# A change to a kernel

A Trainium2 kernel in raw Bass for eight cores. Each change is traced through the code before it is run; then its result is given, and at the end why.

## The inputs

The reference program's inputs, by name, type and shape, before any split over the cores:

~~~text
x: float32 [2, 512, 512]
ctx_2048: float32 [2, 1024, 512]
pos_BxS2: int32 [2, 1024]
itok_BxS_4096_4607: int32 [2, 512]
L0_xattn_Wq: float32 [2048, 512]
L0_xattn_Wk: float32 [512, 512]
L0_xattn_Wv: float32 [512, 512]
L0_xattn_Wo: float32 [512, 2048]
L0_xattn_q_norm_w: float32 [128]
L0_xattn_k_norm_w: float32 [128]
L0_ffn_gate_w: float32 [8, 512]
L0_ffn_w1: float32 [8, 352, 512]
L0_ffn_w2: float32 [8, 512, 352]
L0_ffn_w3: float32 [8, 352, 512]
L0_ffn_sw1: float32 [352, 512]
L0_ffn_sw2: float32 [512, 352]
L0_ffn_sw3: float32 [352, 512]
L0_ffn_expert_bias: float32 [8]
~~~

## The kernel

This version passes the check below. Parts that the changes do not touch are left out, as marked.

~~~python
from contextlib import ExitStack
import numpy as np
from concourse import mybir
F32, F32R, BF16, I32 = mybir.dt.float32, mybir.dt.float32r, mybir.dt.bfloat16, mybir.dt.int32
ACT, ALU, AX = mybir.ActivationFunctionType, mybir.AluOpType, mybir.AxisListType
CORES = 8
P = 128
B, S, D = 2, 512, 512
CTX = 1024
H, KVH, HD = 16, 4, 128
REP = H // KVH
DC = D // P
XB, CB = S // P, CTX // P
KT = XB + CB
# ... lines 15 to 21 left out
E, TOP_K, F = 8, 2, 352
NF = -(-F // P)
FP = NF * P
# ... lines 25 to 29 left out
SLOT = {i: (2 if i in (OWN, LAST) else i % 2 if i < OWN else (i - 1) % 2) for i in range(KT)}
# ... lines 31 to 41 left out
FIRST_MAXIMA = [((0, 4), (h, h + 1)) for h in range(REP)] + [((4, 8), (h, h + 1)) for h in range(REP)] + [
    (tiles, heads) for tiles in ((8, 10), (10, KT)) for heads in ((0, 2), (2, 4))]
NMAX = KC * REP
assert len(FIRST_MAXIMA) == NMAX
X_FREE = 8
MAXIMA_IN = (2, 2, 1, 2, 0, 1, 2, 2)
MAXIMA = {kt: tuple(range(sum(MAXIMA_IN[:kt]), sum(MAXIMA_IN[:kt + 1]))) for kt in range(KT)}
STEPS = KVH * KT
RING = 3
ANGLE_PARTS = (slice(0, 2), slice(2, 6), slice(6, KT))
# ... lines 52 to 58 stand in the diff
    left, parts = 2 * np.pi, []
    for _ in range(3):
        e = np.floor(np.log2(left)) - 7
        part = np.floor(left / 2.0 ** e) * 2.0 ** e
        parts.append(float(part))
        left -= part
# ... lines 65 to 74 left out
    g, kt = divmod(s, KT)
    return (KT - 1) * g + max(kt, 1)
def build(nc, x, ctxt, pos, wk, wv, wq, wo, normw, inv_freq, ident, wexp, sw13, sw2, gate, expert_bias, before, out):
    with ExitStack() as top:
        def sem(name):
            return top.enter_context(nc.semaphore(name))
        def sb(name, shape, dt=F32):
            return top.enter_context(nc.sbuf_tensor(name, shape, dt))
        def overlaid(name, shape):
            with nc.sbuf_tensor(name + "_plain", shape, F32) as plain:
                pass
            with nc.sbuf_tensor(name + "_16", shape[:-1] + [2 * shape[-1]], BF16) as short:
# ... lines 87 to 93 left out
        xres = sb("xres", [P, D])
        idt = sb("idt", [P, P])
        ones = sb("ones", [P, P])
        minus = sb("minus", [P, P], F32R)
        gatew = sb("gatew", [P, DC, E])
        ebias = sb("ebias", [P, E])
        earlier = sb("earlier", [P, E, E])
        mhalf = sb("mhalf", [P, REP])
        posi = sb("posi", [P, KT], I32)
        posf = sb("posf", [P, KT])
        invf = sb("invf", [P, HALF])
        stats = sb("stats", [P, XB + len(HALVES), 6])
        mv = sb("mv", [P, XB + 1, 2])
        vare = sb("vare", [P, XB + 1])
        rstd = sb("rstd", [P, XB + 1])
        ss = sb("ss", [P, 2, REP])
        sse = sb("sse", [P, 2, REP])
# ... lines 111 to 117 stand in the diff
        tied = sb("tied", [P, E, E])
        rank = sb("rank", [P, E])
        weight = sb("weight", [P, E])
        warm = sb("warm", [P, 1])
        WORK = 22400
        work_plain, work, work_16 = overlaid("work", [P, WORK])
        def part(at, n, dt=F32):
            if dt == BF16:
                return work_16[:, 2 * at:2 * (at + n)]
            return (work if dt == F32R else work_plain)[:, at:at + n]
        W = DC * 512
        wkv = part(0, 4 * W, F32R).rearrange("p (k j c d) -> p k j c d", k=2, j=2, c=DC)
        wqs = part(4 * W, 2 * W, F32R).rearrange("p (j c d) -> p j c d", j=2, c=DC)
        at = 6 * W
# ... lines 132 to 157 left out
        at = 0
        p = part(at, RING * 512).rearrange("p (j k) -> p j k", j=RING)
        at += RING * 512
        ph = part(at, RING * 512, F32R).rearrange("p (j k) -> p j k", j=RING)
        at += RING * 512
        pl = part(at, RING * 512, F32R).rearrange("p (j k) -> p j k", j=RING)
        at += RING * 512
        wos = part(at, 2 * REP * D).rearrange("p (j h d) -> p j h d", j=2, h=REP)
        sw2_high = part(at, NF * D, F32R).rearrange("p (f d) -> p f d", f=NF)
        at += 2 * REP * D
        diagm = part(at, 2 * 512, F32R).rearrange("p (j k) -> p j k", j=2)
        xt_split = diagm.rearrange("p j (c k) -> p j c k", c=DC)
        at += 1024
        acc = part(at, 2 * 512).rearrange("p (j k) -> p j k", j=2)
        hs_split = part(at, 2 * FP, F32R).rearrange("p (j k) -> p j k", j=2)
# ... lines 173 to 181 stand in the diff
        kv_places = kv_16[:, :, :].rearrange("p g k -> p (g k)")
        W_OUT = REP * D
        wo_split = kv[:, 0, 0:2 * W_OUT].rearrange("p (j h d) -> p j h d", j=2, h=REP)
        experts = [part(at + e * W_EXP // 2, W_EXP // 2, BF16) for e in range(2)] + [
# ... lines 186 to 188 left out
        sws, sw_low = [part(at, 2 * DC * FP, dt).rearrange("p (k c f) -> p k c f", k=2, c=DC) for dt in (F32, F32R)]
        sw_high = q[:, :, :, :].rearrange("p g j k -> p (g j k)")[:, 0:2 * DC * FP]\
            .rearrange("p (k c f) -> p k c f", k=2, c=DC)
        assert 2 * DC * FP <= (KVH - 1) * 2 * REP * P
        at += 2 * DC * FP
        sw2s, sw2_low = [part(at, NF * D, dt).rearrange("p (f d) -> p f d", f=NF) for dt in (F32, F32R)]
        at += NF * D
        on_high = part(at, REP * P, F32R)
        at += REP * P
        assert at <= WORK
        at = 0
# ... lines 200 to 214 left out
        banks = top.enter_context(nc.psum_tensor("banks", [P, 8, 512], F32))
        ps_p, ps_t, ps_x = [banks[:, j] for j in (0, 1, 4, 5)], [banks[:, j] for j in (2, 3)], banks[:, 6]
        ps_s, ps_acc, ps_o, ps_gr, ps_m = [banks[:, j] for j in range(RING)], banks[:, 3], banks[:, 4], banks[:, 5], \
            [banks[:, j] for j in (6, 7)]
        ps_sums = [ps_gr] * (KVH - 1) + [ps_acc]
# ... lines 220 to 223 left out
        const_loaded, nw_loaded, small_loaded = sem("const_loaded"), sem("nw_loaded"), sem("small_loaded")
        idt_loaded = sem("idt_loaded")
        wk_loaded = [sem(f"wk_loaded{c}") for c in range(DC)]
        wv_loaded = [sem(f"wv_loaded{c}") for c in range(DC)]
        wq_loaded = [sem(f"wq_loaded{j}") for j in range(2)]
        c_loaded = [sem(f"c_loaded{j}") for j in range(2)]
        x_loaded = [sem(f"x_loaded{j}") for j in range(XB)]
        wo_loaded = [sem(f"wo_loaded{j}") for j in range(2)]
        sw_loaded = sem("sw_loaded")
        expert_loaded = [sem(f"expert_loaded{e}") for e in range(E)]
        stored = sem("stored")
        pos_f, ang_step, half_ready, sin_ready, sin_squared, cos_ready = (
            sem("pos_f"), sem("ang_step"), sem("half_ready"), sem("sin_ready"), sem("sin_squared"), sem("cos_ready"))
        made, nw_rot, tabs_done = sem("made"), sem("nw_rot"), sem("tabs_done")
        w_high, w_low, st_high, st_low = sem("w_high"), sem("w_low"), sem("st_high"), sem("st_low")
        wv_low = [sem(f"wv_low{j}") for j in range(2)]
        wq_low = [sem(f"wq_low{j}") for j in range(2)]
        stat_done, mv_done, vare_done, rstd_done = sem("stat_done"), sem("mv_done"), sem("vare_done"), sem("rstd_done")
        xn_done, x_turned = sem("xn_done"), sem("x_turned")
        unit_mm, v_mm = sem("unit_mm"), sem("v_mm")
        kn_copied, squared, rms_eps, rms_done = sem("kn_copied"), sem("squared"), sem("rms_eps"), sem("rms_done")
        direct_done, rot_done, rope_done = sem("direct_done"), sem("rot_done"), sem("rope_done")
        unit_turned, k_high, k_low, v_high, v_low = (
# ... lines 247 to 261 stand in the diff
        xe_done, up_mm, silu_done, h_done, down_mm, y_added = (
            sem("xe_done"), sem("up_mm"), sem("silu_done"), sem("h_done"), sem("down_mm"), sem("y_added"))
        def per_head(ap):
            return ap.rearrange("p (h d) -> p h d", d=HD)
        def tile_of(kind, i):
            if kind == "k":
                cols = slice(i * P, (i + 1) * P)
                return kh[:, :, cols], kl[:, :, cols]
            return per_head(q[:, i, 0]), per_head(q[:, i, 1])
        def diagonal(eng, dst, values, n):
            return eng.tensor_tensor(
                dst, idt[:, :].rearrange("p (h k) -> p h k", h=1).broadcast_to([P, n, P]),
                values.rearrange("p (h k) -> p h k", k=1).broadcast_to([P, n, P]), ALU.mult)
        def out_weights_low(eng, g, h):
            eng.wait_ge(wo_high_done, REP * g + h + 1)
            eng.tensor_tensor(wo_split[:, 1, h], wos[:, g % 2, h], wo_split[:, 0, h].bitcast(F32), ALU.subtract)\
                .then_inc(wo_low_done, 1)
        def sw_piece(n):
# ... lines 280 to 288 stand in the diff
            return ps_p[PROJ.index((kind, i)) % len(ps_p)]
        def table(kind, i):
            return tabs[:, 2 if kind == "q" else i % 2]
        def tables_made(kind, i):
            return OWN + 2 if kind == "q" else i + 1 + (i > OWN)
        with nc.Block() as block:
            @block.sync
            def _(sp):
# ... lines 297 to 300 left out
                def load_wq(g):
                    if g < 2:
                        for done, pieces in ((w_low, DC),) if g == 0 else ((wv_low[0], DC // 2), (wv_low[1], DC // 2)):
                            sp.wait_ge(done, pieces)
                    else:
                        for done in wq_low:
                            sp.wait_ge(done, DC // 2 * (g - 1))
# ... lines 308 to 317 left out
                sp.dma_start(xres[:, :], x[:, 0]).then_inc(x_loaded[0], 16)
# ... lines 319 to 338 left out
                for g in range(2):
                    sp.dma_start(wos[:, g], wo[g]).then_inc(wo_loaded[g], 16)
# ... lines 341 to 345 left out
                for g in range(2, KVH):
                    sp.wait_ge(wo_low_done, REP * (g - 1))
                    sp.dma_start(wos[:, g % 2], wo[g]).then_inc(wo_loaded[g % 2], 16)
                for j, cols in enumerate(HALVES):
                    sp.wait_ge(y_added, j + 2)
                    sp.dma_start(out[:, cols], xres[:, cols]).then_inc(stored, 16)
                sp.wait_ge(stored, 16 * len(HALVES))
            @block.tensor
            def _(pe):
                def project(kind, i, first=0, last=DC):
# ... lines 356 to 368 left out
                    high, low = st[:, SLOT[tile], 0], st[:, SLOT[tile], 1]
# ... lines 370 to 378 left out
                    for c in range(first, last):
                        mm = pe.matmul(ps, low[:, c], weights[:, 0, c], start=False, stop=(c == DC - 1))
                    if last == DC:
                        mm.then_inc(v_mm if kind == "v" else unit_mm, 1)
                def first_keys():
                    ps, weights = bank("k", 0), wkv[:, 0]
                    high, low = st[:, SLOT[0], 0], st[:, SLOT[0], 1]
# ... lines 386 to 390 left out
                    for c in range(DC):
                        pe.matmul(ps, low[:, c], weights[:, 0, c], start=False, stop=False)
                        pe.wait_ge(w_low, c + 1)
                        mm = pe.matmul(ps, high[:, c], weights[:, 1, c], start=False, stop=(c == DC - 1))
                    mm.then_inc(unit_mm, 1)
                def turn(kind, i):
# ... lines 397 to 402 left out
                    for h in range(REP):
                        cols = slice(h * P, (h + 1) * P)
                        mm = pe.transpose(ps_t[u % 2][:, cols], kr[:, u % 2, cols], idt[:, :])
                    mm.then_inc(unit_turned, 1)
                def turn_x(m):
# ... lines 408 to 412 left out
                    for c in range(DC):
                        cols = slice(c * P, (c + 1) * P)
                        mm = pe.transpose(ps_x[:, cols], xring[:, m % 2, cols], idt[:, :])
                    mm.then_inc(x_turned, 1)
                def maxima(g, k):
# ... lines 418 to 425 left out
                    for h in range(*heads):
                        at = (h - heads[0]) * n
                        mm = pe.matmul(ps_m[max_bank(j)][:, at:at + n], q[:, g, 0, h * P:(h + 1) * P],
                                       kh[:, g, first * P:last * P], start=True, stop=True)
                    mm.then_inc(max_mm, 1)
# ... lines 431 to 446 left out
                def shift(s):
                    g = s // KT
                    pe.wait_ge(diagm_done, g + 1)
                    pe.matmul(ps_s[s % RING], minus[:, :], diagm[:, g % 2], start=False, stop=True).then_inc(s_mm, 1)
                def values(s):
                    g, kt = divmod(s, KT)
                    keys = slice(kt * P, (kt + 1) * P)
                    if kt == 0:
                        if g:
                            pe.wait_ge(o_copied, g)
                        else:
                            pe.wait_ge(v_low, KT - 1)
                    elif s == KT - 1:
# ... lines 460 to 462 left out
                    pe.matmul(ps_o, vl[:, g, keys], ph[:, s % RING], start=False, stop=False)
                    pe.wait_ge(pl_done, s + 1)
                    pe.matmul(ps_o, vh[:, g, keys], pl[:, s % RING], start=False, stop=(kt == KT - 1)).then_inc(pv_mm, 1)
# ... lines 466 to 472 stand in the diff
                    mm.then_inc(sums_mm, 1)
                def last_sums():
                    pe.wait_ge(p_done, STEPS)
                    for h in range(REP):
                        cols = slice(h * P, (h + 1) * P)
# ... lines 478 to 497 stand in the diff
                    for h, cols, ps in LAST_OUT:
                        pe.wait_ge(o_copied, g + h + 1)
# ... lines 500 to 506 stand in the diff
                                  .broadcast_to([P, 4, P]), start=True, stop=True)
                pe.wait_ge(made, 3)
                idle(ps_p[-1], WARM_UP)
                first_keys()
                for step, *what in (
# ... lines 512 to 531 left out
                for s in range(STEPS):
# ... lines 533 to 536 left out
                    if g + 1 < KVH and s:
# ... lines 538 to 540 left out
                        last_sums()
                    values(s)
                    if s == STEPS - 3:
                        sums(g)
# ... lines 545 to 555 stand in the diff
                    pe.wait_ge(xn_done, XB + j + 1)
                    for c in range(j * DC // 2, (j + 1) * DC // 2):
                        at = c * P - HALVES[j].start
                        mm = pe.transpose(ps_xt[j][:, at:at + P], xn2[:, c * P:(c + 1) * P], idt[:, :])
                    mm.then_inc(xt_turned, 1)
                idle(ps_o, KEEP_WARM_COPY)
                pe.wait_ge(small_loaded, 48)
                for c in range(DC):
                    pe.wait_ge(xt_copied, c * len(HALVES) // DC + 1)
                    mm = pe.matmul(ps_gate[:, 0:E], xt[:, c], gatew[:, c], start=(c == 0), stop=(c == DC - 1))
                mm.then_inc(gated, 1)
                def up(r, weights, moving):
                    if r >= 2:
                        pe.wait_ge(h_done, r - 1)
                    for k in range(2):
                        ps = (ps_1, ps_3)[k][r % 2]
                        for f in range(NF):
                            cols = slice(f * P, (f + 1) * P)
                            for c in range(DC):
                                mm = pe.matmul(ps[:, cols], weights[:, k, c, cols], moving[:, c],
                                               start=(c == 0), stop=(c == DC - 1))
                    mm.then_inc(up_mm, 1)
                def shared_up(k, chunks):
                    pe.wait_ge(sw_low_done, SW_PIECES)
                    ps = (ps_1, ps_3)[k][0][:, 0:FP]
                    for c in chunks:
                        pe.wait_ge(xt_low_done, c * len(HALVES) // DC + 1)
                        pe.matmul(ps, xt_split[:, 0, c], sw_high[:, k, c], start=(c == 0), stop=False)
                        pe.matmul(ps, xt_split[:, 0, c], sw_low[:, k, c], start=False, stop=False)
                        mm = pe.matmul(ps, xt_split[:, 1, c], sw_high[:, k, c], start=False, stop=(c == DC - 1))
                    if (k, c) == (1, DC - 1):
                        mm.then_inc(up_mm, 1)
                def turn_hidden():
                    pe.wait_ge(h_done, 1)
                    for f in range(NF):
                        cols = slice(f * P, (f + 1) * P)
                        mm = pe.transpose(ps_h[:, cols], hs[:, cols], idt[:, :])
                    mm.then_inc(hs_turned, 1)
                def shared_down():
                    pe.wait_ge(hs_low_done, 1)
                    for f in range(NF):
# ... lines 597 to 599 left out
                        mm = pe.matmul(ps_y, hs_split[:, 1, cols], sw2_high[:, f], start=False, stop=(f == NF - 1))
                    mm.then_inc(down_mm, 1)
                def down(r, hidden, weights):
                    pe.wait_ge(h_done, r + 1)
                    last = r == E
                    for cols, ps in zip(HALVES, ps_last) if last else ((slice(0, D), ps_y),):
                        for f in range(NF):
                            mm = pe.matmul(ps[:, 0:cols.stop - cols.start], hidden[:, f * P:(f + 1) * P],
                                           weights[:, f, cols], start=(f == 0 and (r == 1 or last)),
                                           stop=(f == NF - 1 and last))
                        mm.then_inc(down_mm, 1)
# ... lines 611 to 633 left out
            def _(act):
                def copy(dst, src):
                    return act.activation(dst, src, ACT.Copy)
                def high(i):
                    if i == LAST:
                        act.wait_ge(unit_mm, UNIT["q", KVH - 1] + 1)
# ... lines 640 to 650 left out
                def key_weights_high(c):
                    act.wait_ge(wk_loaded[c], 16)
                    copy(wkv[:, 0, 0, c], wraw[0][:, c]).then_inc(w_high, 1)
                def value_weights_high(c):
                    act.wait_ge(wv_loaded[c], 16)
                    copy(wkv[:, 1, 0, c], wraw[1][:, c]).then_inc(w_high, 1)
                def query_weights_high(g, c):
# ... lines 658 to 660 left out
                    copy(wqs[:, 0, c], wraw[g % 2][:, c]).then_inc(w_high, 1)
# ... lines 662 to 687 left out
                def value_high(i):
                    act.wait_ge(v_mm, i + 1)
                    if i == CB:
                        for done in wq_low:
                            act.wait_ge(done, DC // 2 * (KVH - 1))
                    copy(vh[:, :, i * P:(i + 1) * P], per_head(bank("v", i))).then_inc(v_high, 1)
                def turned_high(kind, i):
# ... lines 695 to 701 left out
                    copy(tile_of(kind, i)[0], per_head(ps_t[u % 2])).then_inc(k_high, 1)
# ... lines 703 to 729 left out
                ):
                    step(*what)
                act.wait_ge(made, 3)
                act.activation(warm[:, :], ones[:, 0:1], ACT.Exp)
                for s in range(STEPS):
                    g, kt = divmod(s, KT)
                    act.wait_ge(s_mm, s + 1)
                    if s >= RING:
                        act.wait_ge(pl_done, s - RING + 1)
                        act.wait_ge(acc_done, used_count(s - RING))
                    act.activation(p[:, s % RING], ps_s[s % RING], ACT.Exp, scale=SCALE).then_inc(p_done, 1)
# ... lines 741 to 769 stand in the diff
                for j in range(len(HALVES)):
                    act.wait_ge(xt_turned, j + 1)
                    copy(xt[:, j * DC // 2:(j + 1) * DC // 2], ps_xt[j][:, 0:D // 2].rearrange("p (c k) -> p c k", k=P))\
                        .then_inc(xt_copied, 1)
                for j in range(len(HALVES)):
                    copy(xt_split[:, 0, j * DC // 2:(j + 1) * DC // 2],
# ... lines 776 to 778 left out
                act.activation(warm[:, :], ones[:, 0:1], ACT.Silu)
                for r in range(1 + E):
# ... lines 781 to 783 left out
                    act.activation(sil[:, r % 2], ps_1[r % 2][:, 0:FP], ACT.Silu).then_inc(silu_done, 1)
                    if r == 3:
                        act.wait_ge(hs_turned, 1)
                        copy(hs_split[:, 0], ps_h[:, 0:FP]).then_inc(hs_high_done, 1)
            @block.gpsimd
            def _(pool):
                def rsqrt(m):
                    pool.wait_ge(mv_done, m + 1)
                    pool.tensor_scalar(vare[:, m:m + 1], mv[:, m, 1:2], LN_EPS, None, ALU.add).then_inc(vare_done, 1)
# ... lines 793 to 812 left out
                def rms(kind, i):
# ... lines 814 to 817 left out
                    pool.tensor_scalar(sse[:, u % 2], ss[:, u % 2], RMS_EPS, None, ALU.add).then_inc(rms_eps, 1)
# ... lines 819 to 840 left out
                pool.memset(ones[:, :], 1.0).then_inc(made, 1)
                pool.wait_ge(made, 2)
                pool.tensor_scalar(minus[:, :], ones[:, :], -1.0, None, ALU.mult).then_inc(made, 1)
                pool.wait_ge(nw_loaded, 16)
                pool.tensor_scalar(nw[:, :, 1, 0:HALF], nw[:, :, 0, HALF:HD], -1.0, None, ALU.mult).then_inc(nw_rot, 1)
# ... lines 846 to 861 left out
                ):
                    step(*what)
# ... lines 864 to 870 left out
                for s in range(STEPS):
                    g, kt = divmod(s, KT)
                    pool.wait_ge(ph_done, s + 1)
                    if s >= RING:
# ... lines 875 to 882 stand in the diff
                            if EXPERT_AFTER[e] == g - 1:
                                load_expert(e)
                rsqrt(XB)
            @block.vector
            def _(dve):
                def angles(k, first, last):
# ... lines 889 to 896 left out
                    for step in range(first, last):
                        if step or k:
                            dve.wait_ge(ang_step, ANGLE_STEPS * k + step)
                        if step == 0:
                            done = dve.tensor_tensor(
                                a, posf[:, tiles].rearrange("p (t a) -> p t a", a=1).broadcast_to(shape),
                                invf[:, :].rearrange("p (a d) -> p a d", a=1).broadcast_to(shape), ALU.mult)
                        elif step == 1:
                            done = dve.tensor_scalar(whole, a, 1 / (2 * np.pi), round_up, ALU.mult, ALU.add)
                        elif step == 2:
                            done = dve.tensor_scalar(whole, whole, round_up, None, ALU.subtract)
                        elif step < ANGLE_STEPS - 1:
                            done = dve.scalar_tensor_tensor(out=a, in0=whole, scalar=-two_pi_parts()[step - 3], in1=a,
                                                            op0=ALU.mult, op1=ALU.add)
                        else:
                            limit = float(np.float32(3.1415925))
                            done = dve.tensor_scalar(a, a, limit, -limit, ALU.min, ALU.max)
                        done.then_inc(ang_step, 1)
                def cosines(k):
                    tiles = ANGLE_PARTS[k]
                    dve.wait_ge(half_ready, k + 1)
                    dve.tensor_tensor(cos[:, tiles], turns[:, tiles], turns[:, tiles], ALU.mult).then_inc(sin_squared, 1)
                    dve.wait_ge(sin_squared, k + 1)
                    dve.tensor_scalar(cos[:, tiles], cos[:, tiles], -2.0, 1.0, ALU.mult, ALU.add).then_inc(cos_ready, 1)
                def low(i):
# ... lines 922 to 964 left out
                def rope(kind, i):
# ... lines 966 to 968 left out
                    dve.tensor_tensor(kr[:, u % 2], kr[:, u % 2], t2, ALU.add).then_inc(rope_done, 1)
                def value_low(i):
                    dve.wait_ge(v_high, i + 1)
                    if i == CB:
                        for done in wq_low:
                            dve.wait_ge(done, DC // 2 * KVH)
# ... lines 975 to 977 left out
                def turned_low(kind, i):
# ... lines 979 to 981 left out
                    dve.tensor_tensor(lower, per_head(ps_t[u % 2]), upper.bitcast(F32), ALU.subtract).then_inc(k_low, 1)
# ... lines 983 to 991 left out
                def shifts(g):
# ... lines 993 to 996 left out
                    if g >= 2:
                        dve.wait_ge(s_mm, KT * (g - 1))
# ... lines 999 to 1002 left out
                for step, *what in (
# ... lines 1004 to 1017 left out
                    (turned_low, "k", 3), (rope, "k", 4), (turned_low, "q", 0), (rotate, "k", 5), (low, 8),
                    (rope, "k", 5), (value_low, 6), (rotate, "k", 6), (query_weights_low, 2, 0),
                    (query_weights_low, 2, 2), (maxima, 0, 0), (turned_low, "k", 4), (rope, "k", 6),
                    (rotate, "k", 7), (maxima, 0, 1), (low, 9), (value_low, 7), (rope, "k", 7),
                    (turned_low, "k", 5), (rotate, "q", 1), (maxima, 0, 2), (query_weights_low, 3, 0),
                    (turned_low, "k", 6), (rope, "q", 1), (maxima, 0, 3), (rotate, "k", 8), (low, 10),
                    (turned_low, "k", 7), (query_weights_low, 3, 2), (rope, "k", 8), (maxima, 0, 4),
                    (rotate, "q", 2), (value_low, 8), (turned_low, "q", 1), (turned_low, "k", 8), (maxima, 0, 5),
                    (rope, "q", 2), (rotate, "k", 9), (low, 11), (rope, "k", 9), (rotate, "q", 3),
                    (turned_low, "q", 2), (maxima, 0, 6), (rope, "q", 3), (rotate, "k", 10), (turned_low, "k", 9),
                    (rope, "k", 10), (value_low, 9), (maxima, 0, 7), (rotate, "k", 11), (turned_low, "q", 3),
                    (rope, "k", 11), (value_low, 10), (maxima, 0, 8), (turned_low, "k", 10), (maxima, 0, 9),
# ... lines 1030 to 1035 stand in the diff
                        dve.wait_ge(p_done, s + 1)
                        if s == 1:
                            dve.wait_ge(k_low, NU)
                        else:
                            dve.wait_ge(acc_done, (KT - 1) * g + kt - 1)
                        last = kt == KT - 1 or s == STEPS - 2
                        if last and g >= 2:
# ... lines 1043 to 1102 stand in the diff
                    .then_inc(mv_done, 1)
                for cols in HALVES:
                    dve.wait_ge(rstd_done, XB + 1)
                    dve.wait_ge(mv_done, XB + 1)
                    dve.tensor_scalar(xn2[:, cols], xres[:, cols], mv[:, XB, 0:1], rstd[:, XB:XB + 1],
                                      ALU.subtract, ALU.mult).then_inc(xn_done, 1)
                for j in range(len(HALVES)):
                    chunks = slice(j * DC // 2, (j + 1) * DC // 2)
                    dve.wait_ge(xt_high_done, j + 1)
                    dve.tensor_tensor(xt_split[:, 1, chunks], xt[:, chunks], xt_split[:, 0, chunks].bitcast(F32),
                                      ALU.subtract).then_inc(xt_low_done, 1)
# ... lines 1114 to 1118 left out
                dve.tensor_tensor(pick[:, :], score[:, :], ebias[:, :], ALU.add).then_inc(picking, 1)
# ... lines 1120 to 1123 left out
                dve.tensor_tensor(tied[:, :, :], tied[:, :, :], earlier[:, :, :], ALU.mult).then_inc(picking, 1)
                dve.wait_ge(picking, 4)
                dve.tensor_tensor(above[:, :, :], above[:, :, :], tied[:, :, :], ALU.add).then_inc(picking, 1)
                dve.wait_ge(picking, 5)
                dve.tensor_reduce(rank[:, :], above[:, :, :], AX.X, ALU.add).then_inc(picking, 1)
                dve.wait_ge(picking, 6)
                dve.scalar_tensor_tensor(out=weight[:, :], in0=rank[:, :], scalar=float(TOP_K), in1=score[:, :],
                                         op0=ALU.is_lt, op1=ALU.mult).then_inc(weighed, 1)
                dve.wait_ge(weighed, 1)
                for j in range(2):
                    diagonal(dve, diag_w[:, j * 4:j * 4 + 4], weight[:, j * 4:j * 4 + 4], 4).then_inc(diagw_done, 1)
# ... lines 1135 to 1141 left out
                def hidden(r, dst):
# ... lines 1143 to 1145 left out
                    dve.tensor_tensor(dst, sil[:, r % 2], ps_3[r % 2][:, 0:FP], ALU.mult).then_inc(h_done, 1)
# ... lines 1147 to 1158 left out
                dve.tensor_tensor(xres[:, :], xres[:, :], ps_y, ALU.add).then_inc(y_added, 1)
                dve.wait_ge(y_added, 1)
                for j, cols in enumerate(HALVES):
                    dve.wait_ge(down_mm, E + j + 1)
                    dve.tensor_tensor(xres[:, cols], xres[:, cols], ps_last[j][:, 0:D // 2], ALU.add).then_inc(y_added, 1)
# ... lines 1164 to 1219 left out
~~~

## The check

Each version is built for the chip and then run in the instruction-level simulator with its race detector on. The run must end, and the outputs must be finite and agree with the reference within bounds. A version can fail by a data race, a semaphore race, a deadlock, NaN or inf, wrong values, a read of memory that it has not written, or a refusal by the build. The simulator fills memory that was never written with NaN and refuses most reads of bytes that still belong to an earlier tile.

## Change 1, to the kernel above

~~~diff
--- before.py
+++ after.py
@@ -52,7 +52,14 @@
 WARM_UP = 9
 KEEP_WARM = 16
 KEEP_WARM_COPY = 2
-SW_PIECES, SW_STEPS = 2 * DC + NF, 6
+SW_PIECES = 2 * DC + NF
+SW_AT = {(1, 10): (0,), (1, 11): (1,), (2, 9): (2,), (2, 10): (3,), (2, 11): (4,),
+         (3, 5): (5,), (3, 6): (6,), (3, 7): (7,), (3, 8): (8,), (3, 9): (9,), (3, 10): (10,)}
+SW_AFTER = {n: -(-(n + 1) * FP // (2 * REP * P)) if n < 2 * DC else KVH - 1 for n in range(SW_PIECES)}
+assert [n for at in sorted(SW_AT) for n in SW_AT[at]] == list(range(SW_PIECES))
+assert all(g >= SW_AFTER[n] for (g, kt), pieces in SW_AT.items() for n in pieces)
+WO_AT = 2
+OUT_AT = 5
 HALVES = tuple(slice(j * D // 2, (j + 1) * D // 2) for j in range(2))
 LAST_OUT = tuple((h, slice(0, D), h) for h in range(REP - 1)) + ((REP - 1, HALVES[0], 6), (REP - 1, HALVES[1], 3))
 def two_pi_parts():
@@ -111,7 +118,7 @@
         rr = sb("rr", [P, 2, REP])
         mx = sb("mx", [P, 2, REP, KC + 1])
         mtop = sb("mtop", [P, 2, REP])
-        inv = sb("inv", [P, REP])
+        inv = sb("inv", [P, 2, REP])
         score = sb("score", [P, E])
         pick = sb("pick", [P, E])
         above = sb("above", [P, E, E])
@@ -173,9 +180,8 @@
         at += 1024
         oraw = part(at, 512)
         at += 512
-        on, on_low = part(at, 512), part(at, 512, F32R)
+        on_low = part(at, 512, F32R)
         at += 512
-        diag_inv = part(at, 512)
         at += 512
         assert at == 6 * W
         assert at + W_EXP == A_EXPERT_END
@@ -247,15 +253,14 @@
             sem("unit_turned"), sem("k_high"), sem("k_low"), sem("v_high"), sem("v_low"))
         max_mm, max_done, max_joined, diagm_done = sem("max_mm"), sem("max_done"), sem("max_joined"), sem("diagm_done")
         s_mm, p_done, ph_done, pl_done, pv_mm = sem("s_mm"), sem("p_done"), sem("ph_done"), sem("pl_done"), sem("pv_mm")
-        acc_done, sums_mm, inv_done, diag_done, spread_mm = (
-            sem("acc_done"), sem("sums_mm"), sem("inv_done"), sem("diag_done"), sem("spread_mm"))
+        acc_done, sums_mm, inv_done = sem("acc_done"), sem("sums_mm"), sem("inv_done")
         part_sums = sem("part_sums")
         sw_high_done, sw_low_done = sem("sw_high_done"), sem("sw_low_done")
         xt_high_done, xt_low_done = sem("xt_high_done"), sem("xt_low_done")
         hs_turned, hs_high_done, hs_low_done = sem("hs_turned"), sem("hs_high_done"), sem("hs_low_done")
         wo_high_done, wo_low_done = sem("wo_high_done"), sem("wo_low_done")
         on_high_done, on_low_done = sem("on_high_done"), sem("on_low_done")
-        o_copied, on_done, wo_mm = sem("o_copied"), sem("on_done"), sem("wo_mm")
+        o_copied, wo_mm, out_mm = sem("o_copied"), sem("wo_mm"), sem("out_mm")
         x_added, xt_turned, xt_copied, gated, scored = (
             sem("x_added"), sem("xt_turned"), sem("xt_copied"), sem("gated"), sem("scored"))
         picking, weighed, diagw_done, wb_mm = sem("picking"), sem("weighed"), sem("diagw_done"), sem("wb_mm")
@@ -280,9 +285,6 @@
             if n < 2 * DC:
                 return tuple(w[:, n // DC, n % DC] for w in (sws, sw_high, sw_low))
             return tuple(w[:, n - 2 * DC] for w in (sw2s, sw2_high, sw2_low))
-        def sw_pieces(kt):
-            step, per_step = kt - (KT - SW_STEPS), -(-SW_PIECES // SW_STEPS)
-            return range(step * per_step, min((step + 1) * per_step, SW_PIECES))
         def sums_of(ps):
             return ps.rearrange("p (h k) -> p h k", k=P)[:, :, 0:1].rearrange("p h a -> p (h a)")
         def bank(kind, i):
@@ -466,7 +468,7 @@
                 def sums(g):
                     pe.wait_ge(acc_done, (KT - 1) * (g + 1) - (g == KVH - 1))
                     if 0 < g < KVH - 1:
-                        pe.wait_ge(x_added, g)
+                        pe.wait_ge(x_added, REP * g)
                     for h in range(REP):
                         cols = slice(h * P, (h + 1) * P)
                         mm = pe.matmul(ps_sums[g][:, cols], acc[:, g % 2, cols], ones[:, :], start=True, stop=True)
@@ -478,20 +480,16 @@
                         mm = pe.matmul(ps_m[1][:, cols], p[:, (STEPS - 1) % RING, cols], ones[:, :],
                                        start=True, stop=True)
                     mm.then_inc(sums_mm, 1)
-                def spread(g):
-                    pe.wait_ge(diag_done, g + 1)
-                    pe.matmul(ps_gr, ones[:, :], diag_inv, start=True, stop=True).then_inc(spread_mm, 1)
-                def project_out(g, heads=range(REP)):
+                def project_out(g, h):
                     pe.wait_ge(on_low_done, g + 1)
-                    pe.wait_ge(on_done, len(HALVES) * (g + 1))
-                    pe.wait_ge(wo_low_done, REP * (g + 1))
-                    for h in heads:
-                        cols = slice(h * P, (h + 1) * P)
-                        pe.matmul(ps_gr, on_high[:, cols], wo_split[:, 0, h], start=(h == 0), stop=False)
-                        pe.matmul(ps_gr, on_high[:, cols], wo_split[:, 1, h], start=False, stop=False)
-                        mm = pe.matmul(ps_gr, on_low[:, cols], wo_split[:, 0, h], start=False, stop=(h == REP - 1))
-                    if h == REP - 1:
-                        mm.then_inc(wo_mm, 1)
+                    pe.wait_ge(wo_low_done, REP * g + h + 1)
+                    pe.wait_ge(inv_done, g + 1)
+                    if g or h:
+                        pe.wait_ge(x_added, REP * g + h)
+                    cols = slice(h * P, (h + 1) * P)
+                    pe.matmul(ps_gr, on_high[:, cols], wo_split[:, 0, h], start=True, stop=False)
+                    pe.matmul(ps_gr, on_high[:, cols], wo_split[:, 1, h], start=False, stop=False)
+                    pe.matmul(ps_gr, on_low[:, cols], wo_split[:, 0, h], start=False, stop=True).then_inc(wo_mm, 1)
                 def project_out_last():
                     g = KVH - 1
                     pe.wait_ge(wo_loaded[g % 2], 16 * (g // 2 + 1))
@@ -500,7 +498,7 @@
                         if cols == HALVES[-1]:
                             pe.wait_ge(inv_done, KVH)
                         pe.matmul(banks[:, ps, 0:cols.stop - cols.start], oraw[:, h * P:(h + 1) * P],
-                                  wos[:, g % 2, h, cols], start=True, stop=True).then_inc(wo_mm, 1)
+                                  wos[:, g % 2, h, cols], start=True, stop=True).then_inc(out_mm, 1)
                 def idle(ps, count):
                     for _ in range(count):
                         pe.matmul(ps, minus[:, :], minus[:, :].rearrange("p (a k) -> p a k", a=1)
@@ -545,11 +543,9 @@
                     if g:
                         if kt == 1:
                             sums(g - 1)
-                        elif kt == 3:
-                            spread(g - 1)
-                        elif kt == 7:
-                            project_out(g - 1, range(REP if g < KVH - 1 else REP - 1))
-                project_out(KVH - 2, (REP - 1,))
+                        elif OUT_AT <= kt < OUT_AT + REP - (g == KVH - 1):
+                            project_out(g - 1, kt - OUT_AT)
+                project_out(KVH - 2, REP - 1)
                 project_out_last()
                 idle(ps_o, KEEP_WARM)
                 for j in range(len(HALVES)):
@@ -741,29 +737,30 @@
                     if s >= RING:
                         act.wait_ge(pv_mm, s - RING + 1)
                     act.activation(ph[:, s % RING], ps_s[s % RING], ACT.Exp, scale=SCALE).then_inc(ph_done, 1)
-                    if g and 1 <= kt <= REP:
+                    if g and WO_AT <= kt < WO_AT + REP:
+                        h = kt - WO_AT
                         act.wait_ge(wo_loaded[(g - 1) % 2], 16 * ((g - 1) // 2 + 1))
                         if g == 1:
                             act.wait_ge(pv_mm, KT)
                         else:
-                            act.wait_ge(wo_mm, g - 1)
-                        copy(wo_split[:, 0, kt - 1], wos[:, (g - 1) % 2, kt - 1]).then_inc(wo_high_done, 1)
-                    if g == KVH - 1 and kt >= KT - SW_STEPS:
-                        act.wait_ge(s_mm, KT * g)
-                        act.wait_ge(wo_low_done, REP * g)
+                            act.wait_ge(wo_mm, REP * (g - 2) + h + 1)
+                        copy(wo_split[:, 0, h], wos[:, (g - 1) % 2, h]).then_inc(wo_high_done, 1)
+                    for n in SW_AT.get((g, kt), ()):
+                        act.wait_ge(s_mm, KT * SW_AFTER[n])
+                        if n >= 2 * DC:
+                            act.wait_ge(wo_low_done, REP * g)
                         act.wait_ge(sw_loaded, 32)
-                        for n in sw_pieces(kt):
-                            copy(sw_piece(n)[1], sw_piece(n)[0]).then_inc(sw_high_done, 1)
-                    if g and kt == 5:
-                        act.wait_ge(on_done, len(HALVES) * g)
+                        copy(sw_piece(n)[1], sw_piece(n)[0]).then_inc(sw_high_done, 1)
+                    if g and kt == 1:
+                        act.wait_ge(o_copied, g)
                         if g > 1:
-                            act.wait_ge(wo_mm, g - 1)
-                        copy(on_high, on).then_inc(on_high_done, 1)
+                            act.wait_ge(wo_mm, REP * (g - 1))
+                        copy(on_high, oraw).then_inc(on_high_done, 1)
                     if (g and kt == 0) or s == STEPS - 1:
                         done = g if kt == 0 else KVH
                         act.wait_ge(pv_mm, KT * done)
                         if done > 1:
-                            act.wait_ge(on_done, len(HALVES) * (done - 1))
+                            act.wait_ge(on_low_done, done - 1)
                         for cols in (slice(0, D),) if s < STEPS - 1 else [slice(h * P, (h + 1) * P) for h in range(REP)]:
                             copy(oraw[:, cols], ps_o[:, cols]).then_inc(o_copied, 1)
                 act.activation(warm[:, :], ones[:, 0:1], ACT.Sigmoid)
@@ -875,8 +872,8 @@
                         pool.wait_ge(pv_mm, s - RING + 1)
                     pool.tensor_tensor(pl[:, s % RING], p[:, s % RING], ph[:, s % RING].bitcast(F32), ALU.subtract)\
                         .then_inc(pl_done, 1)
-                    if 1 <= g < KVH - 1 and 1 <= kt <= REP:
-                        out_weights_low(pool, g - 1, kt - 1)
+                    if 1 <= g < KVH - 1 and WO_AT <= kt < WO_AT + REP:
+                        out_weights_low(pool, g - 1, kt - WO_AT)
                     if g and kt == 1:
                         pool.wait_ge(pv_mm, KT * g)
                         for e in range(E):
@@ -1030,6 +1027,13 @@
                     (maxima, 0, 10), (maxima, 0, 11), (shifts, 0), (turned_low, "k", 11), (value_low, 11),
                 ):
                     step(*what)
+                def add_head(g, h):
+                    dve.wait_ge(wo_mm, REP * g + h + 1)
+                    dve.wait_ge(inv_done, g + 1)
+                    if g or h:
+                        dve.wait_ge(x_added, REP * g + h)
+                    dve.scalar_tensor_tensor(out=xres[:, :], in0=ps_gr, scalar=inv[:, g % 2, h:h + 1], in1=xres[:, :],
+                                             op0=ALU.mult, op1=ALU.add).then_inc(x_added, 1)
                 for s in range(STEPS):
                     g, kt = divmod(s, KT)
                     if 1 <= kt and s < STEPS - 1:
@@ -1043,60 +1047,45 @@
                             dve.wait_ge(sums_mm, g - 1)
                         dve.tensor_tensor(acc[:, g % 2] if last else ps_acc, p[:, (s - 1) % RING] if kt == 1 else ps_acc,
                                           p[:, s % RING], ALU.add).then_inc(acc_done, 1)
+                    if g and OUT_AT + 2 <= kt < OUT_AT + 2 + REP - (g == KVH - 1):
+                        add_head(g - 1, kt - OUT_AT - 2)
                     if g + 1 < KVH:
                         for k in MAXIMA[kt]:
                             maxima(g + 1, k)
                         if kt == 8:
                             shifts(g + 1)
-                    if g == KVH - 1 and 1 <= kt <= REP:
-                        out_weights_low(dve, g - 1, kt - 1)
-                    if g == KVH - 1 and kt >= KT - SW_STEPS:
-                        for n in sw_pieces(kt):
-                            plain, high, low = sw_piece(n)
-                            dve.wait_ge(sw_high_done, n + 1)
-                            dve.tensor_tensor(low, plain, high.bitcast(F32), ALU.subtract).then_inc(sw_low_done, 1)
-                    if g and kt == 5:
+                    if g == KVH - 1 and WO_AT <= kt < WO_AT + REP:
+                        out_weights_low(dve, g - 1, kt - WO_AT)
+                    for n in SW_AT.get((g, kt), ()):
+                        plain, high, low = sw_piece(n)
+                        dve.wait_ge(sw_high_done, n + 1)
+                        dve.tensor_tensor(low, plain, high.bitcast(F32), ALU.subtract).then_inc(sw_low_done, 1)
+                    if g and kt == 4:
                         dve.wait_ge(on_high_done, g)
-                        dve.wait_ge(on_done, len(HALVES) * g)
-                        dve.tensor_tensor(on_low, on, on_high.bitcast(F32), ALU.subtract).then_inc(on_low_done, 1)
+                        if g > 1:
+                            dve.wait_ge(wo_mm, REP * (g - 1))
+                        dve.tensor_tensor(on_low, oraw, on_high.bitcast(F32), ALU.subtract).then_inc(on_low_done, 1)
                     if s == STEPS - 1:
                         dve.wait_ge(sums_mm, KVH)
-                        dve.tensor_copy(inv[:, :], sums_of(ps_sums[g])).then_inc(part_sums, 1)
-                        dve.wait_ge(wo_mm, KVH - 1)
-                        dve.wait_ge(x_added, KVH - 2)
-                        dve.tensor_tensor(xres[:, :], xres[:, :], ps_gr, ALU.add).then_inc(x_added, 1)
+                        dve.tensor_copy(inv[:, g % 2], sums_of(ps_sums[g])).then_inc(part_sums, 1)
+                        add_head(g - 1, REP - 1)
                         dve.wait_ge(part_sums, 1)
                         dve.wait_ge(sums_mm, KVH + 1)
-                        dve.tensor_tensor(inv[:, :], inv[:, :], sums_of(ps_m[1]), ALU.add).then_inc(part_sums, 1)
+                        dve.tensor_tensor(inv[:, g % 2], inv[:, g % 2], sums_of(ps_m[1]), ALU.add).then_inc(part_sums, 1)
                         dve.wait_ge(part_sums, 2)
-                        dve.reciprocal(inv[:, :], inv[:, :]).then_inc(inv_done, 1)
+                        dve.reciprocal(inv[:, g % 2], inv[:, g % 2]).then_inc(inv_done, 1)
                     if g and kt == 2:
                         dve.wait_ge(sums_mm, g)
-                        dve.reciprocal(inv[:, :], sums_of(ps_gr)).then_inc(inv_done, 1)
-                        dve.wait_ge(inv_done, g)
-                        diagonal(dve, diag_inv.rearrange("p (h k) -> p h k", h=REP), inv[:, :], REP)\
-                            .then_inc(diag_done, 1)
-                    if g and kt == 4:
-                        dve.wait_ge(spread_mm, g)
-                        dve.wait_ge(o_copied, g)
-                        if g > 1:
-                            dve.wait_ge(wo_mm, g - 1)
-                        for cols in HALVES:
-                            dve.tensor_tensor(on[:, cols], oraw[:, cols], ps_gr[:, cols], ALU.mult).then_inc(on_done, 1)
-                    if 0 < g < KVH - 1 and kt == 9:
-                        dve.wait_ge(wo_mm, g)
-                        if g > 1:
-                            dve.wait_ge(x_added, g - 1)
-                        dve.tensor_tensor(xres[:, :], xres[:, :], ps_gr, ALU.add).then_inc(x_added, 1)
+                        dve.reciprocal(inv[:, (g - 1) % 2], sums_of(ps_gr)).then_inc(inv_done, 1)
                 dve.wait_ge(inv_done, KVH)
                 for n, (h, cols, ps) in enumerate(LAST_OUT):
-                    dve.wait_ge(wo_mm, KVH + n)
-                    dve.wait_ge(x_added, KVH - 2 + (n + 1 if n < REP else REP))
+                    dve.wait_ge(out_mm, n + 1)
+                    dve.wait_ge(x_added, REP * (KVH - 1) + min(n, REP - 1))
                     dve.scalar_tensor_tensor(out=xres[:, cols], in0=banks[:, ps, 0:cols.stop - cols.start],
-                                             scalar=inv[:, h:h + 1], in1=xres[:, cols], op0=ALU.mult, op1=ALU.add)\
+                                             scalar=inv[:, (KVH - 1) % 2, h:h + 1], in1=xres[:, cols], op0=ALU.mult, op1=ALU.add)\
                         .then_inc(x_added, 1)
                 for j, cols in enumerate(HALVES):
-                    dve.wait_ge(x_added, KVH - 2 + REP + j + 1)
+                    dve.wait_ge(x_added, REP * KVH + j)
                     dve.bn_stats(stats[:, XB + j, :], xres[:, cols]).then_inc(stat_done, 1)
                 dve.wait_ge(stat_done, XB + len(HALVES))
                 dve.bn_aggr(mv[:, XB, :], stats[:, XB:XB + len(HALVES), :].rearrange("p a k -> p (a k)"))\
~~~

### Trace

1. The hunks, in order.
- Constants: `SW_AT`, `SW_AFTER`, `WO_AT = 2`, `OUT_AT = 5` replace `SW_STEPS`.
- `inv` grows to `[P, 2, REP]`.
- `on` and `diag_inv` go; `on_low` keeps its place.
- `diag_done`, `spread_mm`, `on_done` go; `out_mm` comes.
- `sw_pieces` goes.
- `sums`: the `x_added` count becomes `REP * g`.
- PE: `spread` goes; `project_out(g, h)` does one head into `ps_gr` (bank 5); the last group counts on `out_mm`; calls move to kt 5 to 8.
- ACT: wo copies at kt 2 to 5, `on_high` from `oraw` at kt 1, sw pieces by `SW_AT`, the `oraw` copy waits `on_low_done`.
- Pool: wo low parts at kt 2 to 5.
- DVE: `add_head` at kt 7 to 10, `on_low` at kt 4, reciprocal into `inv[:, (g - 1) % 2]`, new `x_added` counts at the end.

2. Sizes: KT = 12, STEPS = 48, REP = 4, FP = 384. `inv` grows by 16 bytes per partition. The two `at += 512` remain, so the printed assertion `at == 6 * W` sees the same total. Space closes.

3. Bank 5 for group 0. `sums(0)` at (1,1) writes `ps_gr`. The reciprocal at (1,2) waits `sums_mm` 1, reads it and raises `inv_done` to 1. `project_out(0, 0)` at (1,5) waits `inv_done` 1, so it cannot overwrite unread sums. Head h waits `x_added` h, raised by the `add_head` that read head h-1. `add_head(0, h)` waits `wo_mm` h+1. `sums(1)` at (2,1) waits `x_added` 4. Writes and reads of bank 5 alternate behind semaphores; the Trainium skill says any two engines touching one bank and quadrant at once raise a collision, and none can here.

4. Accumulation: each head uses `start=True`, then two adds, `stop=True`. Each head is its own closed group, read before the next opens. Per-head scaling happens in `add_head`: `scalar=inv[:, g % 2, h:h + 1]`. The row of `oraw` feeds `lhsT`, so queries are output partitions, and `sums_of` takes a value per query partition and head. The scale is on the right axis, and it matches the final `LAST_OUT` code.

5. Does PE wait on a DVE step that needs PE to go on? `project_out(0, 1)` at PE (1,6) waits `x_added` 1, raised by DVE at (1,7). That DVE step first waits `p_done` for step 19, hence `s_mm` 20. So the scores of a step must be issued at least one step ahead of `values`. Lines 533 to 536, which issue scores and shift, are left out. The ring of three score banks, and ACT's p, ph and PE's values passing through it, are arranged for such a lead, but no printed line states it. The same pattern holds at (1,7) and (1,8), waiting on DVE (1,8) and (1,9).

6. Maxima in the same chain: before reaching (1,7), DVE finishes maxima 8 and 9 of step 6. PE's maxima block (537 to 540, partly left out) stands before `values(s)` and hence before the projection. If it issues a step's maxima in that step or earlier, DVE gets through; at step 8 `shifts(2)` needs `s_mm` 12, long met. `add_head` stands before `maxima` in a DVE step, so PE (1,6) does not need step 7's maxima. No printed wait forms a cycle.

7. ACT order: at (1,0) `oraw` is copied after `pv_mm` 12 and `o_copied` becomes 1. At (1,1) `copy(on_high, oraw)` waits `o_copied` 1. DVE at (1,4) waits `on_high_done` 1 and writes `on_low`. At (2,0) the next `oraw` copy waits `on_low_done` 1, so neither reader loses it. At (2,1) `on_high` waits `wo_mm` 4, and DVE (2,4) does too before writing `on_low`. The last: (3,1) waits 8, set by PE at (2,8). At step 47 the wait is `on_low_done` 3, set at (3,4). Is the earlier write of `on_high` over phase-one memory ordered? It follows `pv_mm` 12, which needs `ph`, `pl` and `diagm`, thus each engine's loop after its first phase.

8. `wo_split`: ACT at (2,2+h) waits `wo_mm` h+1; at (3,2+h) 4+h+1. The Trainium skill says matmuls complete in program order, so the increment on the third matmul covers both earlier reads of that head. The low part follows `wo_high_done`, on Pool for groups 0 and 1 and on DVE at (3,2) to (3,5) for group 2. SP reloads slot 0 after `wo_low_done` 4. `project_out` waits `wo_low_done` REP*g+h+1. This closes.

9. Shared weights early: does piece 0 at (1,10) overwrite live queries? `SW_AFTER` is 1,1,2,2,2,3,3,3 for n = 0 to 7. Each group of `q` is 1024 words; piece 2 spans 768 to 1151 and waits `s_mm` 24, piece 5 spans 1920 to 2303 and waits 36. `shift` raises `s_mm` at a step's last score matmul, and the maxima of a group precede its shift. Covered. Pieces 8 to 10 go into `wos` slot 0 (1536 words) and wait `wo_low_done` 12, set by DVE (3,5), earlier than (3,8). `sw_loaded` 32 is now needed at (1,10). The line issuing that load is left out; the printed SP loop after it waits only for `wo_low_done`, and Pool's printed loop holds no such load. It does not appear among the later printed work.

10. DVE order of pieces follows sorted `SW_AT`, as ACT's does, so `sw_high_done` n+1 names piece n. At (3,8) DVE has already done `add_head(2, 1)` before waiting for ACT, so PE (3,7) is released.

11. Tail: `add_head(2, 0..2)` runs at (3,7) to (3,9), giving `x_added` 11. PE `project_out(2, 3)` after the loop waits 11 and gives `wo_mm` 12. DVE at step 47 copies sums into `inv[:, 1]`, then `add_head(2, 3)` reads `inv[:, 0]`: distinct halves. Group 1's readers of `inv[:, 1]` ended at `x_added` 8, already awaited. `last_sums` stands before the end of PE's loop, so `sums_mm` 5 arrives.

12. `LAST_OUT`: waits on `x_added` are 12, 13, 14, 15, 15; the two half adds touch disjoint columns and raise it to 16 and 17. `bn_stats` waits 16 and 17. Exact. Bank 3 is written only after `inv_done` 4, so its sums are read first.

13. Legality: `add_head` has one PSUM tensor, one SBUF tensor and an SBUF pointer scalar, which the Trainium skill's limit of one PSUM input on VectorE allows. `on_low` and `on_high` read fp32 `oraw` and write F32R. Unnormalised values are bounded by the shift, and the high and low split is relative, so late division keeps accuracy.

14. Forecast: no printed race, stale count or unwritten read survives. The riskiest new access is head h+1 overwriting bank 5, closed by `pe.wait_ge(x_added, REP * g + h)`. What remains is a possible hang from that same wait if the left-out scores run no step ahead. A pass is expected.

Verdict before the run: it passes the check (chance of passing: 83 in 100).

### Result

The version passed the check. It also gave the right result on a Trainium2 chip.

## Why change 1 passed

A near version deadlocked:

~~~text
DeadlockException: Deadlock detected!
simulate(): machine quiescent with 13 timeline(s) still parked — deadlock:
  Core 0: PE waits for DVE, DVE waits for PE.
  Core 0: PE is stuck at I-1060 (Matmult, kernel.py:490): x_added (Sem196) is 0 and must be >= 1. DVE I-3570 (TensorScalarPtr, kernel.py:1035) would add 1, but comes 3 instructions after I-3565, where DVE is stuck; 16 more instructions would add to it.
  Core 0: DVE is stuck at I-3565 (TensorReduce, kernel.py:986): max_mm (Sem169) is 34 and must be >= 35. PE I-1072 (Matmult, kernel.py:430) would add 1, but comes 9 instructions after I-1060, where PE is stuck; 13 more instructions would add to it.
[cut]
~~~

From that version to this one:

~~~diff
--- before.py
+++ after.py
@@ -1048,4 +1048,6 @@
                         dve.tensor_tensor(acc[:, g % 2] if last else ps_acc, p[:, (s - 1) % RING] if kt == 1 else ps_acc,
                                           p[:, s % RING], ALU.add).then_inc(acc_done, 1)
+                    if g and OUT_AT + 2 <= kt < OUT_AT + 2 + REP - (g == KVH - 1):
+                        add_head(g - 1, kt - OUT_AT - 2)
                     if g + 1 < KVH:
                         for k in MAXIMA[kt]:
@@ -1064,6 +1066,4 @@
                             dve.wait_ge(wo_mm, REP * (g - 1))
                         dve.tensor_tensor(on_low, oraw, on_high.bitcast(F32), ALU.subtract).then_inc(on_low_done, 1)
-                    if g and OUT_AT + 2 <= kt < OUT_AT + 2 + REP - (g == KVH - 1):
-                        add_head(g - 1, kt - OUT_AT - 2)
                     if s == STEPS - 1:
                         dve.wait_ge(sums_mm, KVH)
~~~

The change most easily breaks where PE and DVE wait on each other once per head. PE at (1,6) runs `project_out(0, 1)`, which holds at `pe.wait_ge(x_added, REP * g + h)` until DVE has added head 0. DVE does that at (1,7). So nothing DVE meets before `add_head` in step (1,7) may need PE work that follows (1,6).

What keeps this right is the place of `add_head(g - 1, kt - OUT_AT - 2)`: after the running sum and before `for k in MAXIMA[kt]:`. The near version has it below. There PE is stuck on `x_added` 0, must be >= 1, and DVE on `max_mm` 34, must be >= 35.

Each group has 12 maxima (`FIRST_MAXIMA`: 4 + 4 + 4). Count 35 is 24 + 11, so index 10 of group 2, and `MAXIMA[7]` is (10, 11). DVE was therefore in step (1,7), its add 3 instructions further on. The matmul giving 35 comes 9 instructions after PE's stuck one. The cycle follows from the code's queue order and waits; the message shows it. With `add_head` first, DVE needs for it only what PE issued by (1,6). The passing run on the chip is reported too.

The trace in hindsight. The forecast was right. Step 6 decided it: it names the pair PE (1,6) and DVE (1,7), and closes it with "`add_head` stands before `maxima` in a DVE step", the very order in which the near version differs. 

Steps 5, 6 and 9 rested on left-out lines. Step 5's doubt, whether scores run a step ahead, is settled: the near version's DVE had already passed the running sum of (1,7), which needs `p_done` 20. Step 6's condition on PE's maxima is settled as well: `max_mm` 34 is 24 + 10, every maximum through step 6. Step 9's `sw_loaded` 32 arrived, since the version ran to its end. Step 14 ranked the overwrite of bank 5 above the order of `add_head`, though the same wait carries both.

To carry over. When a change makes two in-order engines hand one PSUM bank back and forth inside a loop, check at each handover that the answering engine meets no earlier wait in that trip for work the first engine issues only after its own wait.
